# A change to a kernel

A Trainium2 kernel in raw Bass. Each change is traced through the code before it is run; then its result is given, and at the end why.

## The inputs

From the reference program:

~~~python
kernel_name = 'mk_xattn_ffn_d2_seqx_r4_1cfae7'
~~~

The reference program's inputs, by name, type and shape:

~~~text
x: float32 [4, 512, 512]
ctx_1024: float32 [4, 512, 256]
L0_xattn_Wq: float32 [128, 256]
L0_xattn_bq: float32 [128]
L0_xattn_Wk: float32 [128, 256]
L0_xattn_bk: float32 [128]
L0_ffn_w_router: float32 [512]
L0_ffn_wq: float32 [512, 2048]
L0_ffn_bq: float32 [2048]
L0_ffn_wk: float32 [512, 1024]
L0_ffn_bk: float32 [1024]
L0_ffn_wv: float32 [512, 1024]
L0_ffn_bv: float32 [1024]
L0_ffn_wo: float32 [2048, 512]
L0_ffn_w_gate: float32 [512, 2048]
L0_ffn_w_up: float32 [512, 2048]
L0_ffn_w_down: float32 [2048, 512]
L0_ffn_ln1_w: float32 [512]
L0_ffn_ln2_w: float32 [512]
L1_xattn_Wq: float32 [512, 512]
L1_xattn_bq: float32 [512]
L1_xattn_Wk: float32 [256, 512]
L1_xattn_bk: float32 [512]
L1_xattn_Wv: float32 [256, 512]
L1_xattn_bv: float32 [512]
L1_xattn_Wkv_dca: float32 [256, 1024]
L1_xattn_bkv_dca: float32 [1024]
L1_xattn_qn_w: float32 [32]
L1_xattn_qn_b: float32 [32]
L1_xattn_kn_w: float32 [32]
L1_xattn_kn_b: float32 [32]
L1_xattn_kn_dca_w: float32 [32]
L1_xattn_kn_dca_b: float32 [32]
L1_xattn_Wo: float32 [512, 512]
L1_xattn_bo: float32 [512]
L1_ffn_gate_w: float32 [512, 32]
L1_ffn_w_gate: float32 [32, 512, 352]
L1_ffn_w_up: float32 [32, 512, 352]
L1_ffn_w_down: float32 [32, 352, 512]
L1_ffn_sw_gate: float32 [512, 704]
L1_ffn_sw_up: float32 [512, 704]
L1_ffn_sw_down: float32 [704, 512]
~~~

## The kernel

This version passes the check below. Parts that the changes do not touch are left out, as marked.

~~~python
from contextlib import ExitStack
import numpy as np
import concourse.bass as bass
from concourse import mybir
F32 = mybir.dt.float32
F32R = mybir.dt.float32r
I32 = mybir.dt.int32
U32 = mybir.dt.uint32
ALU = mybir.AluOpType
ACT = mybir.ActivationFunctionType
AX = mybir.AxisListType
P = 128
# ... lines 13 to 23 left out
def sems(nc, c, prefix, names):
    made = [nc.alloc_semaphore(prefix + n) for n in names.split()]
    c.of_stage += made
    return made
# ... lines 28 to 43 left out
def load_constants(nc, c):
    with ExitStack() as stack:
        ctx_rows = sbuf(nc, stack, "ctx_rows", [P, 2, JT, CTX])
        const_loaded, ctx_even, ctx_odd, turned, copied = sems(
# ... lines 48 to 77 left out
def map_attention(nc, c):
    with ExitStack() as stack:
# ... lines 80 to 93 left out
        w_loaded, w_turned, w_copied = sems(nc, c, "a_", "w_loaded w_turned w_copied")
        x_loaded = sems(nc, c, "a_", " ".join(f"x_loaded{b}" for b in range(B)))
        var_ready, rstd_ready, xln_ready, xln_turned, xlnT_ready = sems(
            nc, c, "a_", "var_ready rstd_ready xln_ready xln_turned xlnT_ready")
        qk_ready, qkT_ready, energy_ready, max_ready, exp_ready, prob_ready = sems(
            nc, c, "a_", "qk_ready qkT_ready energy_ready max_ready exp_ready prob_ready")
        prob_turned, attT_ready, mixed, added, dve_chain = sems(
# ... lines 101 to 274 left out
def token_choice_ffn(nc, c):
# ... lines 276 to 284 left out
    with ExitStack() as kept:
# ... lines 286 to 294 left out
        heads_loaded, = sems(nc, c, "b_", "heads_loaded")
        with ExitStack() as stack:
# ... lines 297 to 315 left out
            router_loaded, loaded, var_ready, rstd_ready, score_ready, score_turned, score_T_ready, score_stored, scores_spread = sems(
                nc, c, "b_", "router_loaded loaded var_ready rstd_ready score_ready score_turned score_T_ready score_stored scores_spread")
            chosen_ready, slot_counted, hot_ready, gathered, hot_turned, chain_dve, gate_ready, gate_exp = sems(
                nc, c, "b_", "chosen_ready slot_counted hot_ready gathered hot_turned chain_dve gate_ready gate_exp")
# ... lines 320 to 340 left out
            def _(dve):
# ... lines 342 to 345 left out
                with dve.Fori(0, B) as b:
                    tiles = [bass.ds(b * JT + j, 1) for j in range(JT)]
# ... lines 348 to 360 left out
                with dve.Fori(0, B) as b:
                    for j in range(JT):
                        t = bass.ds(b * JT + j, 1)
# ... lines 364 to 368 left out
                with dve.Fori(0, B) as b:
                    dve.wait_ge(chain_dve, b + first)
                    of_batch = scores_of_batch[:, bass.ds(b, 1), :]
                    for j in range(JT):
                        t = bass.ds(b * JT + j, 1)
# ... lines 374 to 395 left out
                dve.wait_ge(gathered, 1)
# ... lines 397 to 423 left out
            def _(pe):
# ... lines 425 to 443 left out
                last.then_inc(gathered, 1)
# ... lines 445 to 447 left out
        def rms_turned(stack, pre, row, sq, which):
            ms = sbuf(nc, stack, pre + "ms", [P, GROUPS])
            squared, ms_ready, r_ready, row_ready, turned, hT_ready, chained = sems(
# ... lines 451 to 477 left out
        with ExitStack() as stack:
# ... lines 479 to 491 left out
            wo_even, wo_odd, bias_loaded, projected, biased_ready, qk_ready, qk_turned, qkT_ready = sems(
                nc, c, "b_", "wo_even wo_odd bias_loaded projected biased_ready qk_ready qk_turned qkT_ready")
            scored, max_ready, exp_ready, prob_ready, prob_turned, probT_ready, valued, oT_ready, out_ready, added = sems(
                nc, c, "b_", "scored max_ready exp_ready prob_ready prob_turned probT_ready valued oT_ready out_ready added")
            wo_loaded = [wo_even, wo_odd]
            turn_ready, masked, inverted = sems(nc, c, "b_", "turn_ready masked inverted")
# ... lines 498 to 516 left out
            def _(dve):
                rms_dve(dve)
                dve.wait_ge(bias_loaded, 4 * 16)
                def rotate(h, par):
                    dve.wait_ge(projected, h + 1)
                    for g in range(GROUPS):
                        last = nc.vector.tensor_tensor(qkv[:, par, g, :].unsqueeze(1), c.bank[g][:].unsqueeze(1),
                                                       bias[:, bass.ds(h, 1), :], ALU.add)
# ... lines 525 to 589 left out
            def _(pe):
                rms_pe(pe)
                pe.wait_ge(heads_loaded, 3 * CC * 16)
                def project(h, first=False):
                    if not first:
                        pe.wait_ge(biased_ready, h)
                    for g in range(GROUPS):
                        for k in range(CC):
                            last = nc.tensor.matmul(c.bank[g][:], hT[:, k, g * P:(g + 1) * P], w_heads[:, k, bass.ds(h, 1), :],
# ... lines 599 to 651 left out
        with ExitStack() as stack:
# ... lines 653 to 659 left out
            part_loaded = sems(nc, c, "b_", " ".join(f"part{n}_loaded" for n in range(PARTS)))
            gated, upped, silu_ready, mid_ready, mid_turned, midT_ready, out_ready = sems(
                nc, c, "b_", "gated upped silu_ready mid_ready mid_turned midT_ready mlp_ready")
            chain_dve, diff_ready, spread, landed = sems(nc, c, "b_", "chain3 diff_ready spread landed")
# ... lines 664 to 677 left out
            def _(dve):
# ... lines 679 to 694 left out
                for t in range(NT):
                    dve.wait_ge(spread, t + 1)
                    nc.vector.tensor_tensor(c.X[:, t, :], c.X[:, t, :], c.bank[t % 8][:], ALU.add).then_inc(landed, 1)
                    if t > 0:
                        row_stats(nc, dve, c, t - 1, landed, t)
                row_stats(nc, dve, c, NT - 1, landed, NT)
# ... lines 701 to 713 left out
            def _(pe):
# ... lines 715 to 747 left out
                for t in range(NT):
                    if t >= 8:
                        pe.wait_ge(landed, t - 7)
# ... lines 751 to 755 left out
def project_heads(nc, c):
# ... lines 757 to 759 left out
    with ExitStack() as stack:
# ... lines 761 to 781 left out
        q_loaded, loaded, kv_loaded, affine_loaded, var_ready, rstd_ready, rows_ready, rows_turned, rowsT_ready, ctx_ready = sems(
            nc, c, "x_", "q_loaded loaded kv_loaded affine_loaded var_ready rstd_ready rows_ready rows_turned rowsT_ready ctx_ready")
        q_weights_ready, kv_weights_ready, q_done, kv_done, q_copied, k_copied, hvar_ready, hrstd_ready, squared, dve_chain = sems(
            nc, c, "x_", "q_weights_ready kv_weights_ready q_done kv_done q_copied k_copied hvar_ready hrstd_ready squared dve_chain")
        q_scaled, k_scaled, zeroed, stored_even, stored_odd = sems(
# ... lines 787 to 963 left out
def context_attention(nc, c):
# ... lines 965 to 972 left out
    with ExitStack() as stack:
# ... lines 974 to 992 left out
        const_loaded, w_loaded, zeros_set, zeros_stored, sel_ready, blank_set = sems(
            nc, c, "y_", "const_loaded w_loaded zeros_set zeros_stored sel_ready blank_set")
        rows_even, rows_odd, v_even, v_odd = sems(nc, c, "y_", "rows_even rows_odd v_even v_odd")
        q_turned, k_turned, q_high, k_high, q_exact, k_exact, q_low, k_low = sems(
            nc, c, "y_", "q_turned k_turned q_high k_high q_exact k_exact q_low k_low")
        scored, max_ready, nmax_turned, nmaxT_ready, shifted, exp_ready, added_two, added_three = sems(
            nc, c, "y_", "scored max_ready nmax_turned nmaxT_ready shifted exp_ready added_two added_three")
        summed, sums_ready, inverted, scales_ready, main_valued, last_valued, main_scaled, last_scaled = sems(
            nc, c, "y_", "summed sums_ready inverted scales_ready main_valued last_valued main_scaled last_scaled")
        mixed, out_ready, added = sems(nc, c, "y_", "mixed out_ready added")
# ... lines 1003 to 1007 left out
        def _(sp):
# ... lines 1009 to 1021 left out
            LEAST = TOK * TOPK // P // JT
# ... lines 1023 to 1173 left out
        def _(pe):
# ... lines 1175 to 1262 left out
            for g in range(GROUPS + 6):
# ... lines 1264 to 1306 left out
                if GPB + 1 <= g < GROUPS + GPB + 1:
                    if g + 2 < GROUPS:
                        pe.wait_ge(exact_ready[1], g + 3)
                    elif here:
# ... lines 1311 to 1317 left out
TOPK = 6
# ... lines 1319 to 1321 left out
ROUTED_TILES = TOK * TOPK // P + E_
ROUTED_END = NT + ROUTED_TILES
TILES = ROUTED_END + NT
def route_tokens(nc, c, hs, slots, weights, tile_set, tiles_through):
    with ExitStack() as stack:
# ... lines 1327 to 1344 left out
        hot = sbuf(nc, stack, "r_hot", [P, TOPK, NT, E_])
# ... lines 1346 to 1349 left out
        slotsf = sbuf(nc, stack, "r_slotsf", [P, NT, TOPK])
# ... lines 1351 to 1358 left out
        loaded, var_ready, rstd_ready, rows_ready, rows_turned, rowsT_ready, gated, taken = sems(
            nc, c, "r_", "loaded var_ready rstd_ready rows_ready rows_turned rowsT_ready gated taken")
        exped, members_ready, counted, expert_ready, expert_turned, dve_chain, hs_stored, exp_ready, ones_set, hs_ready = sems(
# ... lines 1362 to 1377 left out
        def _(dve):
# ... lines 1379 to 1381 left out
            with dve.Fori(0, B) as b:
                for j in range(JT):
                    t = bass.ds(b * JT + j, 1)
# ... lines 1385 to 1387 left out
                for j in range(JT):
                    t = bass.ds(b * JT + j, 1)
# ... lines 1390 to 1393 left out
                nc.vector.tensor_scalar(score[:, bass.ds(b * JT, JT), :], c.bank[4][:, 0:JT * E_].rearrange("p (j e) -> p j e", j=JT),
# ... lines 1395 to 1420 left out
            link(nc.vector.reduce_sum(wsum[:], top[:, :, 0:TOPK], AX.X))
            link(nc.vector.reciprocal(wsum[:], wsum[:]))
            nc.vector.tensor_tensor(weights[:], top[:, :, 0:TOPK], wsum[:].unsqueeze(2).broadcast_to((P, NT, TOPK)), ALU.mult)
            wide = (P, NT, E_)
            for k in range(TOPK):
# ... lines 1426 to 1429 left out
            for k in range(2, TOPK):
                link(nc.vector.tensor_tensor(member[:], member[:], hot[:, k], ALU.add))
            link(nc.vector.memset(members_before[:, 0, :], 0.0))
            for t in range(1, NT):
                link(nc.vector.tensor_tensor(members_before[:, t, :], members_before[:, t - 1, :], member[:, t - 1, :], ALU.add))
            nc.vector.tensor_tensor(small[:], members_before[:, NT - 1, :], member[:, NT - 1, :], ALU.add).then_inc(members_ready, 1)
            dve.wait_ge(counted, 1)
            nc.vector.tensor_copy(place[:].rearrange("p t e -> p (t e)"), c.bank[5])
            link(nc.vector.tensor_copy(count[:], c.bank[6][:, 0:E_]))
            link(nc.vector.tensor_tensor(over[:], count[:].unsqueeze(2).broadcast_to((P, E_, NT)),
                                         steps[:].unsqueeze(1).broadcast_to((P, E_, NT)), ALU.is_gt))
            link(nc.vector.reduce_sum(tiles[:], over[:], AX.X))
            link(nc.vector.tensor_scalar(tiles[:], tiles[:], 1.0, None, ALU.max))
            link(nc.vector.tensor_tensor_scan(through[:], ones[:, 0:E_], tiles[:], 0.0, ALU.mult, ALU.add))
            link(nc.vector.tensor_tensor(first_slot[:], through[:], tiles[:], ALU.subtract))
            link(nc.vector.tensor_scalar(first_slot[:], first_slot[:], float(P), None, ALU.mult))
            link(nc.vector.tensor_scalar(small[:], through[:], part[:, 0:1], None, ALU.is_le, ALU.add, accum_out=expert_of[:]))
            nc.vector.tensor_scalar(expert_of[:], expert_of[:], float(E_ - 1), 1.0, ALU.min, ALU.add).then_inc(expert_ready, 1)
            link(nc.vector.tensor_tensor(place[:], place[:], first_slot[:].unsqueeze(1).broadcast_to(wide), ALU.add))
            for k in range(TOPK):
                link(nc.vector.tensor_tensor(work[:], hot[:, k], place[:], ALU.mult))
                link(nc.vector.reduce_sum(slotsf[:, :, k], work[:], AX.X))
            nc.vector.tensor_copy(slots[:], slotsf[:])
            nc.vector.tensor_scalar(tiles_through[:, 1:1 + E_], through[0:1, :], float(NT), None, ALU.add)
            nc.vector.tensor_scalar(tiles_through[:, 1 + E_:2 + E_], through[0:1, E_ - 1:E_], 1.0, 8.0, ALU.add, ALU.mult)
            nc.vector.memset(tiles_through[:, 0:1], NT)
            nc.vector.memset(tile_set[:, 0:NT], 0)
            nc.vector.memset(tile_set[:, ROUTED_END:], E_ + 1)
            dve.wait_ge(expert_turned, 1)
            nc.vector.tensor_copy(tile_set[:, NT:ROUTED_END], c.bank[7][0:1, 0:ROUTED_TILES])
        @block.scalar
        def _(act):
            with act.Fori(0, B) as b:
                act.wait_ge(rows_turned, b + 1)
                for k in range(CC):
                    last = nc.scalar.copy(rowsT[:, k, :], c.bank[k])
                last.then_inc(rowsT_ready, 1)
            act.wait_ge(taken, B)
            nc.scalar.activation(score[:], score[:], ACT.Exp).then_inc(exp_ready, 1)
        @block.tensor
        def _(pe):
            pe.wait_ge(loaded, 6 * 16)
            with pe.Fori(0, B) as b:
                pe.wait_ge(rows_ready, b + 1)
                for k in range(CC):
                    for j in range(JT):
                        last = nc.tensor.transpose(c.bank[k][:, j * P:(j + 1) * P], rows[:, j, k * P:(k + 1) * P], c.ident[:])
                last.then_inc(rows_turned, 1)
                pe.wait_ge(rowsT_ready, b + 1)
                for j in range(JT):
                    for k in range(CC):
                        last = nc.tensor.matmul(c.bank[4][:, j * E_:(j + 1) * E_], rowsT[:, k, j * P:(j + 1) * P], w_gate[:, k, :],
                                                start=(k == 0), stop=(k == CC - 1))
                last.then_inc(gated, 1)
            pe.wait_ge(ones_set, 1)
            pe.wait_ge(members_ready, 1)
            nc.tensor.matmul(c.bank[5], tri[:], member[:].rearrange("p t e -> p (t e)"), start=True, stop=False)
            nc.tensor.matmul(c.bank[5], ones[:], members_before[:].rearrange("p t e -> p (t e)"), start=False, stop=True)
            nc.tensor.matmul(c.bank[6][:, 0:E_], ones[:], small[:], start=True, stop=True).then_inc(counted, 1)
            pe.wait_ge(expert_ready, 1)
            nc.tensor.transpose(c.bank[7][0:1, 0:P], expert_of[:], c.ident[:]).then_inc(expert_turned, 1)
def expert_tiles(nc, c, hs, slots, weights, tile_set, tiles_through):
    ME = 3
    cuts = [0, P, 2 * P, M]
    LAST_M = M - 2 * P
    with ExitStack() as stack:
        ones = sbuf(nc, stack, "e_ones", [P, 1])
        gu_in = sbuf(nc, stack, "e_gu_in", [P, CC, 2 * M])
        d_in = sbuf(nc, stack, "e_d_in", [P, ME, D])
        gu_high, gu_low = [sbuf(nc, stack, f"e_gu_{part}", [P, 2, CC, 2 * M], F32R) for part in ("high", "low")]
        d_high, d_low = [sbuf(nc, stack, f"e_d_{part}", [P, 2, ME, D], F32R) for part in ("high", "low")]
        row = [sbuf(nc, stack, f"e_row{n}", [P, D]) for n in range(2)]
        rowT_high = [sbuf(nc, stack, f"e_rowT_high{n}", [P, CC, P], F32R) for n in range(2)]
        rowT_low = [sbuf(nc, stack, f"e_rowT_low{n}", [P, CC, P], F32R) for n in range(2)]
        silu = [sbuf(nc, stack, f"e_silu{n}", [P, M]) for n in range(2)]
        mid = [sbuf(nc, stack, f"e_mid{n}", [P, M]) for n in range(2)]
        midT_high = sbuf(nc, stack, "e_midT_high", [P, ME, P], F32R)
        midT_low = sbuf(nc, stack, "e_midT_low", [P, ME, P], F32R)
        y = [sbuf(nc, stack, f"e_y{n}", [P, D]) for n in range(2)]
        RING = 4
        held = [hs[:, n:n + 1, :] for n in range(NT)] + [c.ctxT[:, n // KC, n % KC:n % KC + 1, :] for n in range(B * KC)]
        gathered = [held[ring * TOPK:(ring + 1) * TOPK] for ring in range(RING)]
        LAG = 2
        row_even, row_odd, y_even, y_odd, scattered = sems(nc, c, "e_", "row_even row_odd y_even y_odd scattered")
        weighed, x_stored, sets_high = sems(nc, c, "e_", "weighed x_stored sets_high")
        gathered_in = sems(nc, c, "e_", " ".join(f"gathered{n}" for n in range(RING)))
        row_loaded, y_stored = [row_even, row_odd], [y_even, y_odd]
        gate_loaded, up_loaded, down_loaded, arrivals_seen, ones_set, high_ready, gate_split, up_split, down_split = sems(
            nc, c, "e_", "gate_loaded up_loaded down_loaded arrivals_seen ones_set high_ready gate_split up_split down_split")
        row_turned, rowT_high_ready, rowT_low_ready, gate_done, up_done, silu_ready, mid_ready, mid_turned = sems(
            nc, c, "e_", "row_turned rowT_high_ready rowT_low_ready gate_done up_done silu_ready mid_ready mid_turned")
        midT_high_ready, midT_low_ready, down_done, y_copied = sems(
            nc, c, "e_", "midT_high_ready midT_low_ready down_done y_copied")
        block = stack.enter_context(nc.Block())
        G, U, XT, HT, Y = [c.bank[0], c.bank[1]], [c.bank[2], c.bank[3]], c.bank[4], c.bank[5], [c.bank[6], c.bank[7]]
        @block.sync
        def _(sp):
            def load(n, gate, up, down, again=True):
                if again:
                    sp.wait_ge(gate_split, n)
                sp.dma_start(gu_in[:, :, 0:M], gate.rearrange("(k p) n -> p k n", p=P)).then_inc(gate_loaded, 16)
                if again:
                    sp.wait_ge(up_split, n)
                sp.dma_start(gu_in[:, :, M:2 * M], up.rearrange("(k p) n -> p k n", p=P)).then_inc(up_loaded, 16)
                if again:
                    sp.wait_ge(down_split, n)
                sp.dma_start(d_in[:, 0:2, :], down[0:2 * P, :].rearrange("(k p) n -> p k n", p=P)).then_inc(down_loaded, 16)
                sp.dma_start(d_in[0:LAST_M, 2, :], down[2 * P:M, :]).then_inc(down_loaded, 16)
            def shared(n, half, again=True):
                part = slice(half * M, (half + 1) * M)
                load(n, c.dram["L1_ffn_sw_gate"][:, part], c.dram["L1_ffn_sw_up"][:, part], c.dram["L1_ffn_sw_down"][part, :], again)
            shared(0, 0, again=False)
            with sp.Fori(0, E_) as e:
                load(e + 1, *(c.dram[w][bass.ds(e, 1)].rearrange("a k n -> (a k) n")
                              for w in ("L1_ffn_w_gate", "L1_ffn_w_up", "L1_ffn_w_down")))
            shared(E_ + 1, 1)
            for t in range(NT):
                sp.wait_ge(weighed, TOPK * (t + 1))
                sp.dma_start(c.out.rearrange("b (j p) d -> p (b j) d", p=P)[:, t, :], c.X[:, t, :]).then_inc(x_stored, 16)
            sp.wait_ge(x_stored, 16 * NT)
        @block.gpsimd
        def _(pool):
            def arrived(sem, n):
                pool.wait_ge(sem, n)
                pool.nop().then_inc(arrivals_seen, 1)
            def split(n, par):
                done = pool.value_load(tiles_through[0:1, bass.ds(n - 2, 1)], min_val=1, max_val=TILES)
                pool.wait_ge(up_done, done)
                arrived(gate_loaded, 16 * (n + 1))
                nc.gpsimd.tensor_tensor(gu_high[:, par, :, 0:M], gu_in[:, :, 0:M], ones[:].unsqueeze(2).broadcast_to((P, CC, M)), ALU.mult).then_inc(high_ready, 1)
                arrived(up_loaded, 16 * (n + 1))
                nc.gpsimd.tensor_tensor(gu_high[:, par, :, M:2 * M], gu_in[:, :, M:2 * M], ones[:].unsqueeze(2).broadcast_to((P, CC, M)), ALU.mult).then_inc(high_ready, 1)
                pool.wait_ge(high_ready, 3 * (n - 2) + 1)
                nc.gpsimd.tensor_tensor(gu_low[:, par, :, 0:M], gu_in[:, :, 0:M], gu_high[:, par, :, 0:M].bitcast(F32),
                                        ALU.subtract).then_inc(gate_split, 1)
                pool.wait_ge(high_ready, 3 * (n - 2) + 2)
                nc.gpsimd.tensor_tensor(gu_low[:, par, :, M:2 * M], gu_in[:, :, M:2 * M],
                                        gu_high[:, par, :, M:2 * M].bitcast(F32), ALU.subtract).then_inc(up_split, 1)
                pool.wait_ge(down_done, done)
                arrived(down_loaded, 32 * (n + 1))
                nc.gpsimd.tensor_tensor(d_high[:, par, 0:2, :], d_in[:, 0:2, :], ones[:].unsqueeze(2).broadcast_to((P, 2, D)), ALU.mult)
                nc.gpsimd.tensor_tensor(d_high[0:LAST_M, par, 2, :], d_in[0:LAST_M, 2, :], ones[0:LAST_M].broadcast_to((LAST_M, D)), ALU.mult).then_inc(high_ready, 1)
                pool.wait_ge(high_ready, 3 * (n - 2) + 3)
                nc.gpsimd.tensor_tensor(d_low[:, par, 0:2, :], d_in[:, 0:2, :], d_high[:, par, 0:2, :].bitcast(F32), ALU.subtract)
                nc.gpsimd.tensor_tensor(d_low[0:LAST_M, par, 2, :], d_in[0:LAST_M, 2, :],
                                        d_high[0:LAST_M, par, 2, :].bitcast(F32), ALU.subtract).then_inc(down_split, 1)
            nc.gpsimd.memset(ones[:], 1.0).then_inc(ones_set, 1)
            pool.wait_ge(ones_set, 1)
            for t in range(NT):
                for k in range(TOPK):
                    nc.gpsimd.indirect_dma_start(c.dram["d_sorted"], bass.IndirectOffsetOnAxis(ap=slots[:, t, k:k + 1], axis=0),
                                                 hs[:, t, :], None).then_inc(scattered, 16)
            with pool.Fori(1, E_ // 2 + 1) as n:
                for par in range(2):
                    split(n * 2 + par, par)
            pool.wait_ge(scattered, NT * TOPK * 16)
            real = pool.value_load(tiles_through[0:1, 1 + E_:2 + E_], min_val=8, max_val=16 * (ROUTED_TILES // 2))
            for par in range(2):
                pool.wait_ge(y_stored[par], real)
                pool.nop().then_inc(arrivals_seen, 1)
            for t in range(NT):
# ... lines 1591 to 1596 stand in the diff
            return ((gate_loaded, gate_split, 16, [(gu_in[:, :, 0:M], gu_high[:, par, :, 0:M], gu_low[:, par, :, 0:M])]),
                    (up_loaded, up_split, 16, [(gu_in[:, :, M:2 * M], gu_high[:, par, :, M:2 * M], gu_low[:, par, :, M:2 * M])]),
                    (down_loaded, down_split, 32, [(d_in[:, 0:2, :], d_high[:, par, 0:2, :], d_low[:, par, 0:2, :]),
                                                   (d_in[0:LAST_M, 2, :], d_high[0:LAST_M, par, 2, :], d_low[0:LAST_M, par, 2, :])]))
        hs_tiles = c.dram["d_hs"].rearrange("(t p) d -> p t d", p=P)
        sorted_tiles = c.dram["d_sorted"].rearrange("(t p) d -> p t d", p=P)
        y_tiles = c.dram["d_y"].rearrange("(t p) d -> p t d", p=P)
        @block.scalar
        def _(act):
            def load(source, t, par):
                act.dma_start(row[par][:].unsqueeze(1), source[:, bass.ds(t, 1), :]).then_inc(row_loaded[par], 16)
            def silus(i, par):
                act.wait_ge(gate_done, i + 1)
                nc.scalar.activation(silu[par][:], G[par][:, 0:M], ACT.Silu).then_inc(silu_ready, 1)
            def copy_rowT(i, par):
                act.wait_ge(row_turned, i + 1)
                nc.scalar.copy(rowT_high[par][:], XT.rearrange("p (k n) -> p k n", k=CC)).then_inc(rowT_high_ready, 1)
            def copy_midT(i):
                act.wait_ge(mid_turned, i + 1)
                nc.scalar.copy(midT_high[:, 0:2, :], HT[:, 0:2 * P].rearrange("p (k n) -> p k n", k=2))
                nc.scalar.copy(midT_high[0:LAST_M, 2, :], HT[0:LAST_M, 2 * P:3 * P]).then_inc(midT_high_ready, 1)
            def store(i, par):
                act.wait_ge(y_copied, i + 1)
                act.dma_start(y_tiles[:, bass.ds(i - NT, 1), :], y[par][:].unsqueeze(1)).then_inc(y_stored[par], 16)
            def steps(i, par, more=True, source=None, t=None, stores=True, old=True):
                silus(i, par)
                if old:
                    copy_midT(i - 1)
                if more:
                    copy_rowT(i + 1, 1 - par)
                if source is not None:
                    load(source, t, 1 - par)
                if stores:
                    store(i - 2, par)
            def high_parts(n):
                for loaded, _, count, tiles in pieces(n):
                    act.wait_ge(loaded, count * (n + 1))
                    for whole, high, _ in tiles:
                        last = nc.scalar.copy(high, whole)
                    last.then_inc(sets_high, 1)
            load(hs_tiles, 0, 0)
            load(hs_tiles, 1, 1)
            copy_rowT(0, 0)
            load(hs_tiles, 2, 0)
            high_parts(0)
            for i in range(2):
                steps(i, i, source=hs_tiles, t=i + 3, stores=False, old=(i > 0))
            high_parts(1)
            with act.Fori(1, NT // 2 - 2) as n:
                for par in range(2):
                    steps(n * 2 + par, par, source=hs_tiles, t=n * 2 + par + 3, stores=False)
            for i in range(NT - 4, NT + 2):
                if i + 3 < NT:
                    steps(i, i % 2, source=hs_tiles, t=i + 3, stores=False)
                else:
                    if i + 3 == NT:
                        act.wait_ge(scattered, NT * TOPK * 16)
                    steps(i, i % 2, source=sorted_tiles, t=i + 3 - NT, stores=False)
            with act.Fori(NT // 2 + 1, ROUTED_END // 2 - 2) as n:
                for par in range(2):
                    steps(n * 2 + par, par, source=sorted_tiles, t=n * 2 + par + 3 - NT)
            for i in range(ROUTED_END - 4, ROUTED_END + 2):
                if i + 3 < ROUTED_END:
                    steps(i, i % 2, source=sorted_tiles, t=i + 3 - NT)
                else:
                    steps(i, i % 2, source=hs_tiles, t=i + 3 - ROUTED_END)
            with act.Fori(ROUTED_END // 2 + 1, TILES // 2 - 2) as n:
                for par in range(2):
                    steps(n * 2 + par, par, source=hs_tiles, t=n * 2 + par + 3 - ROUTED_END, stores=False)
            for i in range(TILES - 4, TILES):
                if i + 3 < TILES:
                    steps(i, i % 2, source=hs_tiles, t=i + 3 - ROUTED_END, stores=False)
                else:
                    steps(i, i % 2, more=(i + 1 < TILES), stores=False)
            copy_midT(TILES - 1)
        @block.vector
        def _(dve):
            def low_rowT(i, par):
                dve.wait_ge(rowT_high_ready, i + 1)
                nc.vector.tensor_tensor(rowT_low[par][:], XT.rearrange("p (k n) -> p k n", k=CC),
                                        rowT_high[par][:].bitcast(F32), ALU.subtract).then_inc(rowT_low_ready, 1)
            def low_midT(i):
                dve.wait_ge(midT_high_ready, i + 1)
                nc.vector.tensor_tensor(midT_low[:, 0:2, :], HT[:, 0:2 * P].rearrange("p (k n) -> p k n", k=2),
                                        midT_high[:, 0:2, :].bitcast(F32), ALU.subtract)
                nc.vector.tensor_tensor(midT_low[0:LAST_M, 2, :], HT[0:LAST_M, 2 * P:3 * P],
                                        midT_high[0:LAST_M, 2, :].bitcast(F32), ALU.subtract).then_inc(midT_low_ready, 1)
            def multiply(i, par):
                dve.wait_ge(silu_ready, i + 1)
                dve.wait_ge(up_done, i + 1)
                nc.vector.tensor_tensor(mid[par][:], silu[par][:], U[par][:, 0:M], ALU.mult).then_inc(mid_ready, 1)
            def copy_y(i, par, stored=None):
                dve.wait_ge(down_done, i + 1)
                if stored is not None:
                    dve.wait_ge(y_stored[par], stored)
                nc.vector.tensor_copy(y[par][:], Y[par]).then_inc(y_copied, 1)
            def add_y(i, par, t):
                dve.wait_ge(down_done, i + 1)
                x = c.X[:, bass.ds(t, 1), :]
                nc.vector.tensor_tensor(x, x, Y[par].unsqueeze(1), ALU.add).then_inc(y_copied, 1)
            def weigh(t, ring, first, last):
                if first == 0:
                    dve.wait_ge(y_copied, ROUTED_END + t + 1)
                    dve.wait_ge(gathered_in[ring], TOPK * 16 * ((t - ring) // RING + 1))
                x = c.X[:, bass.ds(t, 1), :]
                for k in range(first, last):
                    if k > 0:
                        dve.wait_ge(weighed, t * TOPK + k)
                    nc.vector.scalar_tensor_tensor(x, gathered[ring][k], weights[:, bass.ds(t, 1), k:k + 1], x,
                                                   ALU.mult, ALU.add).then_inc(weighed, 1)
            def low_parts(n):
                for p, (_, split, _, tiles) in enumerate(pieces(n)):
                    dve.wait_ge(sets_high, 3 * n + p + 1)
                    for whole, high, low in tiles:
                        last = nc.vector.tensor_tensor(low, whole, high.bitcast(F32), ALU.subtract)
                    last.then_inc(split, 1)
            def steps(i, par, more=True, weighs=None, ring=None):
                low_midT(i - 1)
                if more:
                    low_rowT(i + 1, 1 - par)
                if weighs is not None:
                    weigh(weighs, ring, 0, TOPK // 2)
                multiply(i, par)
                if weighs is not None:
                    weigh(weighs, ring, TOPK // 2, TOPK)
            low_rowT(0, 0)
            low_parts(0)
            low_rowT(1, 1)
            multiply(0, 0)
            for i in range(1, 4):
                steps(i, i % 2)
                add_y(i - 1, (i - 1) % 2, i - 1)
                if i == 2:
                    low_parts(1)
            with dve.Fori(2, NT // 2) as n:
                for par in range(2):
                    steps(n * 2 + par, par)
                    add_y(n * 2 + par - 1, 1 - par, n * 2 + par - 1)
            for i in range(NT, NT + 4):
                steps(i, i % 2)
                if i == NT:
                    add_y(i - 1, 1, i - 1)
                else:
                    copy_y(i - 1, (i - 1) % 2, 16 if i == NT + 3 else None)
            with dve.Fori(NT // 2 + 2, ROUTED_END // 2) as n:
                for par in range(2):
                    steps(n * 2 + par, par)
                    copy_y(n * 2 + par - 1, 1 - par, 16 * (n - NT // 2 - 1 + par))
            for i in range(ROUTED_END, ROUTED_END + LAG):
                steps(i, i % 2)
                if i == ROUTED_END:
                    copy_y(i - 1, 1, 16 * (ROUTED_TILES // 2 - 1))
                else:
                    add_y(i - 1, (i - 1) % 2, i - 1 - ROUTED_END)
            LOOPED = (NT - LAG - 2) // RING * RING
            with dve.Fori(0, LOOPED // RING) as n:
                for ring in range(RING):
                    i = n * RING + (ROUTED_END + LAG + ring)
                    steps(i, ring % 2, weighs=n * RING + ring, ring=ring)
                    add_y(i - 1, 1 - ring % 2, i - 1 - ROUTED_END)
            for t in range(LOOPED, NT - LAG):
                i = ROUTED_END + LAG + t
                steps(i, i % 2, more=(i + 1 < TILES), weighs=t, ring=t % RING)
                add_y(i - 1, (i - 1) % 2, i - 1 - ROUTED_END)
            low_midT(TILES - 1)
            add_y(TILES - 1, 1, NT - 1)
            for t in range(NT - LAG, NT):
                weigh(t, t % RING, 0, TOPK)
        @block.tensor
        def _(pe):
            def turn_row(i, par, loads):
                pe.wait_ge(row_loaded[par], loads)
                for k in range(CC):
                    last = nc.tensor.transpose(XT[:, k * P:(k + 1) * P], row[par][:, k * P:(k + 1) * P], c.ident[:])
                last.then_inc(row_turned, 1)
            def turn_mid(i, par):
                pe.wait_ge(mid_ready, i + 1)
                for k in range(ME):
                    n = cuts[k + 1] - cuts[k]
                    last = nc.tensor.transpose(HT[0:n, k * P:(k + 1) * P], mid[par][:, cuts[k]:cuts[k + 1]], c.ident[:])
                last.then_inc(mid_turned, 1)
            def product(bank, par, buffer, at, low_parts=None):
                for k in range(CC):
                    for part, w in enumerate((gu_high, gu_low)):
                        nc.tensor.matmul(bank[:, 0:M].unsqueeze(1), rowT_high[par][:, k, :],
                                         w[:, bass.ds(buffer, 1), k, at:at + M], start=(k == 0 and part == 0), stop=False)
                if low_parts is not None:
                    pe.wait_ge(rowT_low_ready, low_parts)
                for k in range(CC):
                    last = nc.tensor.matmul(bank[:, 0:M].unsqueeze(1), rowT_low[par][:, k, :],
                                            gu_high[:, bass.ds(buffer, 1), k, at:at + M],
                                            start=False, stop=(k == CC - 1))
                return last
            def down(i, par, e, before=None):
# ... lines 1791 to 1795 left out
                for k in range(ME):
                    n = cuts[k + 1] - cuts[k]
                    for part, w in enumerate((d_high, d_low)):
                        nc.tensor.matmul(Y[par].unsqueeze(1), midT_high[0:n, k, :], w[0:n, bass.ds(buffer, 1), k, :],
                                         start=(k == 0 and part == 0), stop=False)
                pe.wait_ge(midT_low_ready, i + 1)
                for k in range(ME):
                    n = cuts[k + 1] - cuts[k]
                    last = nc.tensor.matmul(Y[par].unsqueeze(1), midT_low[0:n, k, :], d_high[0:n, bass.ds(buffer, 1), k, :],
                                            start=False, stop=(k == ME - 1))
                last.then_inc(down_done, 1)
            def set_of(i):
                return pe.value_load(tile_set[0:1, bass.ds(i, 1)], min_val=0, max_val=E_ + 1)
# ... lines 1809 to 1837 left out
def routed_ffn(nc, c):
    with ExitStack() as stack:
        slots = sbuf(nc, stack, "f_slots", [P, NT, TOPK], U32)
        weights = sbuf(nc, stack, "f_weights", [P, NT, TOPK])
# ... lines 1842 to 1844 left out
        route_tokens(nc, c, hs, slots, weights, tile_set, tiles_through)
        expert_tiles(nc, c, hs, slots, weights, tile_set, tiles_through)
def build(nc, aps, out):
# ... lines 1848 to 1851 left out
    with ExitStack() as stack:
# ... lines 1853 to 1859 left out
        half_set, = sems(nc, c, "g_", "half_set")
# ... lines 1861 to 1871 left out
def shape_tables():
# ... lines 1873 to 1875 left out
    slots = np.arange(2 * P)
    causal = np.stack([slots[None, :] <= (g * P + p)[:, None] for g in range(2)], 1)
# ... lines 1878 to 1914 left out
~~~

## The check

Each version is built for the chip and then run in the instruction-level simulator with its race detector on. The run must end, and the outputs must be finite and agree with the reference within bounds. A version can fail by a data race, a semaphore race, a deadlock, NaN or inf, wrong values, a read of memory that it has not written, or a refusal by the build. The simulator fills memory that was never written with NaN and refuses most reads of bytes that still belong to an earlier tile. The race detector takes semaphore waits and drains, with what follows from them, as order. Queue order serves between TensorE's matmuls and transposes, except in the row-tile case below; on another engine it does not order a compute instruction's write after an earlier compute instruction's read, whatever the distance. It also counts as data races, when nothing orders them, two engines on one PSUM bank and 32-partition quadrant, reads included; two matmuls from different row tiles of one tiling mode into one bank and quadrant; and two Pool instructions in which different Q7 cores both read or both write the same 16 partitions, the cores being counted from each operand's start partition. A wait on an engine's compute instruction covers its earlier compute instructions. Most reads of SBUF or PSUM bytes last written under another tensor's name are refused, padding included.

## Change 1, to the kernel above

~~~diff
--- before.py
+++ after.py
@@ -1591,6 +1591,10 @@
                 if t >= RING:
                     pool.wait_ge(weighed, TOPK * (t - RING + 1))
                 for k in range(TOPK):
+                    if k >= 2:
+                        pool.wait_ge(gathered_in[t % RING], 16 * (t // RING * TOPK + k - 1))
+                    elif t >= 1:
+                        pool.wait_ge(gathered_in[(t - 1) % RING], 16 * ((t - 1) // RING * TOPK + TOPK + k - 1))
                     nc.gpsimd.indirect_dma_start(gathered[t % RING][k][:, 0, :], None, c.dram["d_y"],
                                                  bass.IndirectOffsetOnAxis(ap=slots[:, t, k:k + 1], axis=0)).then_inc(gathered_in[t % RING], 16)
         def pieces(par):
~~~

### Trace

1. The one hunk is in Pool's final gather loop of `expert_tiles`. Before the gather for (t, k) it adds `pool.wait_ge(gathered_in[t % RING], 16 * (t // RING * TOPK + k - 1))` for k >= 2, and a wait on `gathered_in[(t - 1) % RING]` for k of 0 or 1 with t >= 1. It touches only the four `gathered_in` semaphores. Buffers, shapes, slot indices and the increment are unchanged.

2. Who increments these semaphores? Only the gathers, each with `.then_inc(gathered_in[t % RING], 16)`, six per t. With RING = 4 and TOPK = 6, semaphore 0 receives t = 0, 4, 8 and so on, 96 per t. The existing printed waiter is DVE in `weigh`: `dve.wait_ge(gathered_in[ring], TOPK * 16 * ((t - ring) // RING + 1))`, so 96 for t = 0 and 192 for t = 4.

3. Can the new waits block for ever? First trip, t = 0: k = 0 and 1 issue at once; k = 2 asks 16 with 32 due; k = 3 asks 32 with 48 due; k = 5 asks 64 with 80 due. At t = 1, k = 0 asks semaphore 0 for 16*(0+6+0-1) = 80 and k = 1 asks 96, with 96 due. Each threshold is at or below what earlier gathers deliver.

4. A middle trip, t = 4: the wait on `weighed` for 6 stands first, as before. k = 0 asks semaphore 3 for 80 and k = 1 for 96, both supplied by t = 3. k = 2 asks semaphore 0 for 16*(6+1) = 112; t = 0 gave 96, and gathers k = 0 and 1 of t = 4 make 128 due. The last t follows the same formulas, one gather behind. DVE's progress needs only gathers issued earlier, plus `y_copied`, which does not depend on these waits. No cycle appears.

5. Do the data accesses stay ordered? DVE reads `gathered[ring][k]` after the full 96 multiple, and a buffer is rewritten only after `pool.wait_ge(weighed, TOPK * (t - RING + 1))`. Both lines remain. The reads of `d_y` still come after the waits on `y_stored`. The new waits only add order to those accesses.

6. Is each new wait met by one definite set of increments? Take t = 0, k = 2: it asks `gathered_in[0]` >= 16. Gathers 0 and 1 have both been issued on that semaphore with nothing between them (k = 1 at t = 0 takes neither branch). The Trainium skill's DMA page states that a DMA runs on up to 16 engines, each posting +1 as its share lands, and that two DMAs in flight sharing one semaphore let a wait for the first pass on the second's early increments. So 16 may be 10 from gather 0 and 6 from gather 1.

7. Could Pool queue order rescue this? The same page says nothing orders DMAs across the 16 engines, and issuing on one queue does not make completion FIFO. Between gathers 0 and 1 no wait exists. The threshold can thus be reached by different increments, on every first trip.

8. The pattern repeats. At k = 3 the threshold is 32, while gather 2 has been issued and gathers 0 and 1 need not both be complete. At t = 1, k = 0, threshold 80 is asked while the last gathers of t = 0 may be adding up to 96. At t = 4, k = 2, threshold 112 is asked with gathers 0 and 1 of that t both outstanding. Only k = 1 for t >= 1 asks a full multiple of 96, which needs every increment.

9. Does the surrounding code tolerate such partial waits? `scattered` is awaited only at its full count, `row_even`/`row_odd` and `y_even`/`y_odd` split streams by parity, and `gathered_in` was awaited by DVE only at the whole six. The new waits fall below what is already in flight, unlike these.

10. Operands and values: the new index `(t - 1) % RING` is 0 to 3, and `k - 1` is at least 1 where used. These are plain Python integers for an ordinary wait, with no allocation.

11. Weighing: no hang, no new data race and no value change appears, since nothing consumes bytes on the strength of the partial waits. The intermediate waits with two gathers in flight on one semaphore are a semaphore race, met first at t = 0, k = 2, on every schedule. The forecast is that the check reports it there.

Verdict before the run: it fails with a semaphore race (chance of passing: 8 in 100).

### Result

The version failed with a semaphore race.

~~~text
SemaphoreRace: Pool (I-7780) waits for semaphore $126 e_gathered0 >= 16, which can be met by Pool (I-7774) (incremented it to 16) and also by Pool (I-7777) (incremented it to 32): on hardware the wait may pass after either.
~~~

## Trying a fix

Step 6 found it. Pool's wait for `e_gathered0` >= 16 can be met by I-7774, to 16, or I-7777, to 32: gathers 0 and 1 of t = 0. Each gather two in flight needs its own counter; parity of `k` gives that, and `weigh` must then await both.

~~~diff
--- before.py
+++ after.py
@@ -1513,5 +1513,5 @@
         row_even, row_odd, y_even, y_odd, scattered = sems(nc, c, "e_", "row_even row_odd y_even y_odd scattered")
         weighed, x_stored, sets_high = sems(nc, c, "e_", "weighed x_stored sets_high")
-        gathered_in = sems(nc, c, "e_", " ".join(f"gathered{n}" for n in range(RING)))
+        gathered_in = sems(nc, c, "e_", "gathered_even gathered_odd")
         row_loaded, y_stored = [row_even, row_odd], [y_even, y_odd]
         gate_loaded, up_loaded, down_loaded, arrivals_seen, ones_set, high_ready, gate_split, up_split, down_split = sems(
@@ -1592,10 +1592,8 @@
                     pool.wait_ge(weighed, TOPK * (t - RING + 1))
                 for k in range(TOPK):
-                    if k >= 2:
-                        pool.wait_ge(gathered_in[t % RING], 16 * (t // RING * TOPK + k - 1))
-                    elif t >= 1:
-                        pool.wait_ge(gathered_in[(t - 1) % RING], 16 * ((t - 1) // RING * TOPK + TOPK + k - 1))
+                    if t > 0 or k >= 2:
+                        pool.wait_ge(gathered_in[k % 2], 16 * (t * (TOPK // 2) + k // 2))
                     nc.gpsimd.indirect_dma_start(gathered[t % RING][k][:, 0, :], None, c.dram["d_y"],
-                                                 bass.IndirectOffsetOnAxis(ap=slots[:, t, k:k + 1], axis=0)).then_inc(gathered_in[t % RING], 16)
+                                                  bass.IndirectOffsetOnAxis(ap=slots[:, t, k:k + 1], axis=0)).then_inc(gathered_in[k % 2], 16)
         def pieces(par):
             return ((gate_loaded, gate_split, 16, [(gu_in[:, :, 0:M], gu_high[:, par, :, 0:M], gu_low[:, par, :, 0:M])]),
@@ -1702,5 +1700,6 @@
                 if first == 0:
                     dve.wait_ge(y_copied, ROUTED_END + t + 1)
-                    dve.wait_ge(gathered_in[ring], TOPK * 16 * ((t - ring) // RING + 1))
+                    for parity in range(2):
+                        dve.wait_ge(gathered_in[parity], TOPK // 2 * 16 * (t + 1))
                 x = c.X[:, bass.ds(t, 1), :]
                 for k in range(first, last):
~~~

Each gather now waits for every earlier gather of its parity, so one increment of 16 is outstanding per semaphore and two gathers stay in flight. DVE asks both for 48 * (t + 1), the exact sum through t; later increments follow those counted. The final count, 48 * NT, is half of `scattered`'s. Buffer reuse still waits on `weighed`. The remaining risks are a left-out use of `gathered_in` and the extra wait in DVE's loop; both look small. Chance of passing: 92 in 100.

The patched version passed the check.

The pass confirms that a counter per parity of `k` makes each wait definite and that both waits in `weigh` end; the patched version was not run on a chip. It cures the fault and gives up nothing of the change: each gather still waits for the one two before it. DVE's 48 * (t + 1) on both counters covers the gathers through t. The pass shows no trouble from left-out lines.

## Why change 1 failed

The deciding rule is in the message, and the Trainium skill's DMA page gives its mechanism: a wait must be met by one definite set of increments, while the engines of two DMAs in flight post theirs independently. Before the change, in the printed code, only DVE waited on these counters, for all six gathers of t. The next increments of the same semaphore, at t + RING, stood behind Pool's wait on `weighed`, which DVE raises after its own wait, so they could not be mixed in.

On a chip the partial wait does not prove that the earlier gather has landed. Yet no bytes are consumed on it: DVE still waits for 96 per round, and reuse still waits on `weighed`. By the printed code the data would be right, with only the limit on gathers in flight loosened (not run).

The trace in hindsight. The forecast was right. Step 6 decided it. Step 4 is wrong to say that `y_copied` does not depend on the new waits: the count that `weigh` needs for t = 1, ROUTED_END + 2, comes from an `add_y` that stands after `weigh` of t = 0 in DVE's program, and that `weigh` waits for gathers behind the new waits. No cycle follows, since those gathers are all earlier ones. Step 8 holds on a recount: at t = 1, k = 1 semaphore 0 is asked for 96, all that is due, and at t = 4, k = 2 it is asked for 112 with 128 due. Step 10 is wrong in one detail: `k - 1` is at least 1 only in the k >= 2 branch; in the other, with k of 0 or 1, it is -1 or 0, and `TOPK + k - 1` is 5 or 6, so nothing follows from the slip. The result bears out steps 6 and 7: the check does object to an intermediate count on two outstanding gathers. Steps 3 to 5, no hang and no data race, were not tested on the failing version beyond this first failure; the patched version, in which each gather likewise waits for the one two before it, ran to the end without either.

To carry over. When waits are added to limit DMAs in flight, compare each threshold with everything already issued on that semaphore; if more is due than is asked, and the further increments are not ordered after those that the wait counts, different DMAs can meet the wait, so alternate semaphores or ask for the full count. DVE's waits in the patch may find more than 48 * (t + 1) due and are safe, because Pool issues each further gather on a counter only after the earlier ones on it have landed.
